# A change to a kernel

A Trainium2 kernel in raw Bass. Each change is traced through the code before it is run; then its result is given, and at the end why.

## The inputs

From the reference program:

~~~python
kernel_name = 'mk_flamingo_gated_d1_seqx_r4_8be621'
~~~

The reference program's inputs, by name, type and shape:

~~~text
x: float32 [16, 128, 512]
ctx_1024: float32 [16, 128, 256]
fside_BxSx2_0: float32 [16, 128, 2]
g_xattn: float32 [1]
g_ffn: float32 [1]
L0_xattn_Wq: float32 [512, 512]
L0_xattn_Wkv: float32 [256, 1024]
L0_xattn_Wout: float32 [512, 512]
L0_xattn_bout: float32 [512]
L0_ffn_gate_w: float32 [16, 512]
L0_ffn_w1: float32 [16, 704, 512]
L0_ffn_w2: float32 [16, 512, 352]
L0_ffn_shared_w1: float32 [1408, 512]
L0_ffn_shared_w2: float32 [512, 704]
~~~

## The kernel

This version passes the check below. Parts that the changes do not touch are left out, as marked.

~~~python
# ... lines 1 to 3 stand in the diff
F32 = mybir.dt.float32
F32R = mybir.dt.float32r
I32 = mybir.dt.int32
U32 = mybir.dt.uint32
ALU = mybir.AluOpType
ACT = mybir.ActivationFunctionType
AX = mybir.AxisListType
P = 128
BATCHES = 16
D = 512
DC = D // P
CTX = 256
CC = CTX // P
HEADS = 32
HD = D // HEADS
ANG = 8
GROUPS = 8
TOKENS = BATCHES * P
EXPERTS = 16
TOPK = 6
WIDTH = 352
WC = [(0, 128), (128, 128), (256, 96)]
SHARED = 2
BLOCK = 128
SLOTS = 2
# ... lines 29 to 36 stand in the diff
EPS = 1e-5
SCALE = HD ** -0.5
TWO_PI = 6.283185307179586
TWO_PI_HI = 6.28125
NEWTON = 3
RSQRT_BITS = 1597463007.0
ROUND = 12582912.0
# ... lines 44 to 55 left out
def constants():
    import numpy as np
# ... lines 58 to 73 left out
def need(eng, sem, value):
    if isinstance(value, int) and value <= 0:
        return
    eng.wait_ge(sem, value)
def waits_apart(eng, passed, *waits):
    for sem, v in waits:
        need(eng, sem, v)
    if any(not isinstance(v, int) for _, v in waits):
        eng.sem_inc(passed, 1)
class Chain:
    def __init__(self, eng, sem, per, block):
        self.eng, self.sem, self.per, self.base, self.k = eng, sem, per, block * per, 0
# ... lines 86 to 88 left out
    def sync(self, passed=None, *others):
        if passed:
            waits_apart(self.eng, passed, (self.sem, self.base + self.k), *others)
        else:
            need(self.eng, self.sem, self.base + self.k)
    def end(self):
        assert self.k == self.per, (self.k, self.per)
def rounds(eng, blocks, depth, peeled, one_round):
    def place(r, k):
# ... lines 98 to 105 left out
def build(nc, x, ctx_t, pos, wq, wkv, wout, bout, gates, gate_w, w1, w2, cf, out):
    rows = nc.dram_tensor("expert_rows", (ROWS, ROW), F32, kind="Internal").ap()
    y_rows = nc.dram_tensor("y_rows", (BLOCKS * BLOCK, D), F32, kind="Internal").ap()
    x1_rows = nc.dram_tensor("x1_rows", (BATCHES, P, D), F32, kind="Internal").ap()
    x2_rows = nc.dram_tensor("x2_rows", (BATCHES, P, D), F32, kind="Internal").ap()
    table_dram = nc.dram_tensor("block_table", (BLOCKS, T_N), I32, kind="Internal").ap()
    with ExitStack() as whole:
# ... lines 113 to 118 left out
        def sem(name):
            return whole.enter_context(nc.semaphore(name))
        bank = [whole.enter_context(nc.psum_tensor(f"bank{i}", [P, 512], F32)) for i in range(8)]
        w1_raw, w2_raw = sb(whole, "w1_raw", [P, DC, 2 * WIDTH]), sb(whole, "w2_raw", [P, 3, D])
        w1_hi, w1_lo = ([[sb(whole, f"w1_{part}_{d}_{half}", [P, SLOTS * WIDTH], F32R) for half in range(2)]
                         for d in range(DC)] for part in ("hi", "lo"))
        w2_hi, w2_lo = ([sb(whole, f"w2_{part}_{c}", [P, SLOTS * D], F32R) for c in range(3)] for part in ("hi", "lo"))
        const = sb(whole, "const", [P, C_N])
        table = sb(whole, "table", [1, T_N * BLOCKS], I32)
        ends_i = sb(whole, "ends_i", [P, EXPERTS], I32)
        pad_at = sb(whole, "pad_at", [P, EXPERTS], I32)
        table_p = sb(whole, "table_p", [P, T_N], I32)
        slots_all, y_step = sb(whole, "slots_all", [P, BATCHES * 8]), sb(whole, "y_step", [P, EXPERTS])
        tanh2 = sb(whole, "tanh2", [P, 2])
        ident = const[:, C_ID:C_ID + P]
        w1_in, w2_in = sem("w1_in"), sem("w2_in")
        w_hi_made, w1_made, w2_made = sem("w_hi_made"), sem("w1_made"), sem("w2_made")
        h_mm, y_mm = sem("h_mm"), sem("y_mm")
# ... lines 137 to 143 stand in the diff
        def split_w1(pool, e):
            s = slice(e % SLOTS * WIDTH, (e % SLOTS + 1) * WIDTH)
            halves = [slice(0, WIDTH), slice(WIDTH, 2 * WIDTH)]
            pool.wait_ge(w1_in, 16 * (e + 1))
            for d in range(DC):
                for half in range(2):
                    nc.gpsimd.tensor_copy(w1_hi[d][half][:, s], w1_raw[:, d, halves[half]]).then_inc(w_hi_made, 1)
            for d in range(DC):
                pool.wait_ge(w_hi_made, 11 * e + 2 * d + 2)
                for half in range(2):
                    nc.gpsimd.tensor_tensor(w1_lo[d][half][:, s], w1_raw[:, d, halves[half]],
                                            w1_hi[d][half][:, s].bitcast(F32), ALU.subtract).then_inc(w1_made, 1)
        def split_w2(pool, e):
            s = slice(e % SLOTS * D, (e % SLOTS + 1) * D)
            pool.wait_ge(w2_in, 32 * (e + 1))
            for c, (_, m) in enumerate(WC):
                nc.gpsimd.tensor_copy(w2_hi[c][0:m, s], w2_raw[0:m, c, :]).then_inc(w_hi_made, 1)
            pool.wait_ge(w_hi_made, 11 * (e + 1))
            for c, (_, m) in enumerate(WC):
                nc.gpsimd.tensor_tensor(w2_lo[c][0:m, s], w2_raw[0:m, c, :], w2_hi[c][0:m, s].bitcast(F32),
                                        ALU.subtract).then_inc(w2_made, 1)
        def load_after_split(pool, e):
            pool.wait_ge(w1_made, 8 * e)
            pool.wait_ge(w2_made, 3 * e)
            load_w(nc.gpsimd, e)
        phase_a(nc, sb, sem, bank, const, ident, table, table_dram, table_p, table_in, ends_i, pad_at, pads_out,
                slots_all, y_step, tanh2, scattered, load_w, split_w1, split_w2, load_after_split, twice,
                x, ctx_t, pos, wq, wkv, wout, bout, gates, gate_w, cf, rows, x1_rows, x2_rows)
        phase_b(nc, sb, sem, bank, const, ident, table, table_in, ends_i, pad_at, pads_out, slots_all, y_step, tanh2,
                scattered, split_w1, split_w2, load_after_split, w1_hi, w1_lo, w2_hi, w2_lo, w1_made, w2_made, h_mm, y_mm,
                rows, y_rows, x1_rows, x2_rows, out)
def phase_a(nc, sb, sem, bank, const, ident, table, table_dram, table_p, table_in, ends_i, pad_at, pads_out,
            slots_all, y_step, tanh2, scattered, load_w, split_w1, split_w2, load_after_split, twice,
            x, ctx_t, pos, wq, wkv, wout, bout, gates, gate_w, cf, rows, x1_rows, x2_rows):
    with ExitStack() as st:
# ... lines 179 to 236 left out
        cnt, nblk, ends, past, past_end = (t(n, [P, EXPERTS]) for n in ("cnt", "nblk", "ends", "past", "past_end"))
        over, ends3 = (w[:].rearrange("p a b -> p (a b)")[:, 0:256].rearrange("p (a b) -> p a b", a=EXPERTS) for w in soft)
        tb = t("tb", [P, 8])
# ... lines 240 to 286 left out
        def _(sp):
# ... lines 288 to 294 left out
            def first_pads(experts):
                for e in experts:
                    first = sp.value_load(pad_at[0:1, e:e + 1], min_val=e * CAP, max_val=e * CAP + TOKENS)
                    sp.dma_start(rows[bass.ds(first, P), :], pad_zeros).then_inc(pads_out[0], 16)
            def one_round(at):
                if at(LOAD):
                    b, j, n = at(LOAD)
                    waits_apart(sp, passed_sp, (xn_done, b - 1))
                    if not (isinstance(b, int) and b == 0):
                        sp.dma_start(x_sb[j][:], x[b]).then_inc(x_in[j], 16)
                    waits_apart(sp, passed_sp, (c_lo_done, b))
# ... lines 306 to 314 left out
                if at(PLACE):
                    b, j, n = at(PLACE)
                    waits_apart(sp, passed_sp, (x1_done, b + 1))
                    sp.dma_start(x1_rows[b], x1[:]).then_inc(x1_out, 16)
                    waits_apart(sp, passed_sp, (row_done, b + 1))
                    sp.dma_start(x2_rows[b], row[j][:, 0:D]).then_inc(x2_out[j], 16)
                    if isinstance(b, int) and b == BATCHES - 1:
# ... lines 322 to 325 left out
                        sp.dma_start(table_dram, table_p[0:BLOCKS, :]).then_inc(table_out, 16)
                        first_pads(range(2, 4))
                        sp.wait_ge(table_out, 16)
                        sp.dma_start(table[:], table_dram.rearrange("(a g) c -> a (g c)", a=1)).then_inc(table_in, 16)
            rounds(sp, BATCHES, DEPTH, PEELED, one_round)
            sp.wait_ge(x1_out, BATCHES * 16)
            for j in range(2):
                sp.wait_ge(x2_out[j], BATCHES // 2 * 16)
        @block.gpsimd
        def _(pool):
# ... lines 336 to 341 left out
            def pairs(out_t, cos, sin, chain, done, b):
# ... lines 343 to 347 left out
                g.tensor_tensor(o[:, :, 1], s[:, :, 0], c[:, :, 1], ALU.add).then_inc(done, 1)
            def rsqrt(stat, y, chain_sem, done, b):
# ... lines 350 to 356 left out
                for k in range(NEWTON):
# ... lines 358 to 361 left out
                    last = g.tensor_tensor(y[:], y[:], newt[:], ALU.mult)
# ... lines 363 to 365 left out
                    else:
                        last.then_inc(done, 1)
                ch.end()
            def scatter(b, j, n):
                waits_apart(pool, passed_p, (slot_done, b + 1), (wrow_done, b + 1))
                for k in range(TOPK):
                    g.indirect_dma_start(rows, bass.IndirectOffsetOnAxis(slots[j][:, k:k + 1], 0), row[j][:], None)\
                        .then_inc(scattered[j], 16)
# ... lines 374 to 382 left out
            def one_round(at):
# ... lines 384 to 391 left out
                if at(LOAD):
                    b, j, n = at(LOAD)
                    waits_apart(pool, passed_p, (var1, b + 1), (xn_done, b))
                    rsqrt(mean1, rstd1, newton1, rstd1_done, b)
                if at(TAIL):
                    b, j, n = at(TAIL)
                    waits_apart(pool, passed_p, (var2, b + 1), (row_done, b))
                    rsqrt(mean2, rstd2, newton2, rstd2_done, b)
                if at(PLACE):
                    if isinstance(at(PLACE)[0], int) and at(PLACE)[0] == BATCHES - 1:
                        pool.wait_ge(pv_mm, GROUPS * BATCHES)
# ... lines 403 to 408 left out
        def _(act):
# ... lines 410 to 424 left out
            def attend(at, u):
                if at(ATTEND):
# ... lines 427 to 429 left out
                    for h in range(4):
                        last = a.activation(soft[u % 2][:, h, :], bank[2 + u % 2][:, h * P:(h + 1) * P], ACT.Exp,
                                            bias=smax[u % 2][:, h:h + 1])
                    last.then_inc(exp_done, 1)
# ... lines 434 to 511 left out
        def _(pe):
            def three(dst, lhs, rhs, chunks, lhs_at, rhs_at):
                n = 0
                for c in range(chunks):
                    for l, r in ((0, 0), (0, 1), (1, 0)):
                        last = nc.tensor.matmul(dst, lhs_at(lhs[l], c), rhs_at(rhs[r], c),
# ... lines 518 to 520 left out
            def four_transposes(dst, src):
                for c in range(DC):
                    last = nc.tensor.transpose(dst[:, c * P:(c + 1) * P], src[:, c * P:(c + 1) * P], ident)
# ... lines 524 to 527 left out
            def score_pair(at, u):
                if at(ATTEND):
# ... lines 530 to 534 left out
                    for c in range(2):
                        for w in (u, u + 1):
                            r, ch = 32 * (w % 4), 2 * (w // 4) + c
                            last = nc.tensor.matmul(bank[2 + w % 2][:, c * 2 * P:(c + 1) * 2 * P],
# ... lines 539 to 541 left out
                            if c == 1:
                                last.then_inc(score_mm, 1)
            def probs(at, u):
                of, v = earlier(at, u, 1)
                if of:
# ... lines 547 to 549 left out
                    for h in range(4):
                        last = nc.tensor.transpose(bank[4 + v % 2][:, h * P:(h + 1) * P], soft[v % 2][:, h, :], ident)
                    last.then_inc(prob_mm, 1)
            def values(at, u):
                of, v = earlier(at, u, 2)
                if of:
# ... lines 556 to 563 left out
                    for i in range(4):
                        h = (2 * (v // 4) + i // 2) * 8 + (v % 4) * 2 + i % 2
                        last = nc.tensor.matmul(bank[6 + v // 4][32 * i:32 * i + HD + 1, (v % 4) * P:(v % 4 + 1) * P],
                                                v_one[j][:, h, :], soft_t[v % 2][:, i, :], start=True, stop=True)
                    last.then_inc(pv_mm, 1)
# ... lines 569 to 607 left out
            def project_out(half, b, j, n):
# ... lines 609 to 612 left out
                for c in (2 * half, 2 * half + 1):
                    for l, r in ((0, 0), (0, 1), (1, 0)):
                        last = nc.tensor.matmul(bank[1][:], at_parts[l][:, c, :], o_w[r][:, c, :],
                                                start=(c == 0 and l == 0 and r == 0), stop=(c == DC - 1 and l == 1))
                if half == 1:
                    last.then_inc(o_mm, 1)
# ... lines 619 to 622 left out
            def gate_logits(b, j, n):
# ... lines 624 to 626 left out
                for c in range(DC):
                    nc.tensor.matmul(gate_cols, x2_hi[:, c, :], gate_both[:, c, :], start=(c == 0), stop=False)
                    last = nc.tensor.matmul(gate_cols[:, 0:EXPERTS], x2_lo[:, c, :], gate_hi[:, c, :],
                                            start=False, stop=(c == DC - 1))
                last.then_inc(gate_mm, 1)
# ... lines 632 to 640 left out
            def count():
                pe.wait_ge(seen_done, BATCHES)
# ... lines 643 to 675 left out
        def _(dve):
            v = nc.vector
            def first_angles():
# ... lines 679 to 685 left out
                v.tensor_scalar(ang[:, 1], ang[:, 0], TWO_PI / 4, None, ALU.add).then_inc(angles, 1)
                dve.wait_ge(angles, 3)
                v.tensor_scalar(turn[:], ang[:], 1 / TWO_PI, ROUND, ALU.mult, ALU.add).then_inc(angles, 1)
                dve.wait_ge(angles, 4)
                v.tensor_scalar(turn[:], turn[:], -ROUND, None, ALU.add).then_inc(angles, 1)
# ... lines 691 to 694 left out
                v.scalar_tensor_tensor(out=turn[:], in0=turn[:], scalar=-(TWO_PI - TWO_PI_HI), in1=ang[:],
                                       op0=ALU.mult, op1=ALU.add).then_inc(angles, 1)
# ... lines 697 to 721 left out
            def rotate(src, cos_o, sin_o, b, done):
                s4 = src.rearrange("p (h a c) -> p h a c", h=HEADS, c=2)
                for k, dst in ((1, cos_o), (0, sin_o)):
                    one = sincos[:, k, bass.ds(b, 1), :].rearrange("p o a -> p (o a)")
                    last = v.tensor_tensor(dst[:].rearrange("p (h a c) -> p h a c", h=HEADS, c=2), s4,
                                           one[:, None, :, None].to_broadcast([P, HEADS, ANG, 2]), ALU.mult)
                    last.then_inc(done, 1)
            def load(u, b, j, n):
                if u == 3:
                    dve.wait_ge(x_in[j], 16 * (n + 1))
                    v.bn_stats(stats[:], x_sb[j][:]).then_inc(stats1_done, 1)
                    waits_apart(dve, passed_v, (stats1_done, b + 1), (xn_done, b))
# ... lines 734 to 761 left out
            def normalised_row(b, j, n):
# ... lines 763 to 766 left out
                v.tensor_scalar(row[j][:, 0:D].rearrange("p (q c e) -> p c q e", q=4, c=DC),
                                x1[:].rearrange("p (c q e) -> p c q e", c=DC, q=4), mean2[:, 0:1], rstd2[:, 0:1],
                                ALU.subtract, ALU.mult).then_inc(row_done, 1)
            def tail(u, b, j, n, ch):
                if u in (0, 2):
# ... lines 772 to 777 left out
                    for c in range(2):
                        src, scale = (w.rearrange("p (v a c e) -> p v a c e", v=4, a=2, c=2)[:, :, c]
                                      for w in (bank[6 + k][:], rsum[:, 16 * k:16 * k + 16]))
                        last = v.tensor_tensor(
# ... lines 782 to 785 left out
                        else:
                            last.then_inc(attn_done if k else half_read, 1)
# ... lines 788 to 796 left out
            def residual(b, j, n, ch):
# ... lines 798 to 800 left out
                v.scalar_tensor_tensor(out=x1[:], in0=proj, scalar=tanh2[:, 0:1], in1=x_res[:],
                                       op0=ALU.mult, op1=ALU.add).then_inc(x1_done, 1)
# ... lines 803 to 807 left out
            def gate(u, b, j, n, ch):
# ... lines 809 to 813 left out
                if u == 1:
# ... lines 815 to 821 left out
                    v.tensor_scalar(gneg[:], gmax[:], -1.0, None, ALU.mult).then_inc(gneg_done, 1)
                if u == 3:
# ... lines 824 to 838 left out
                    v.tensor_reduce(mask[:], pick[:].rearrange("p k e -> p e k"), AX.X, ALU.add).then_inc(mask_done, 1)
                    dve.wait_ge(mask_done, b + 1)
                    v.scalar_tensor_tensor(out=row[j][:, ROW_W:ROW_W + EXPERTS], in0=prob[:], scalar=tanh2[:, 1:2],
                                           in1=mask[:], op0=ALU.mult, op1=ALU.mult).then_inc(wrow_done, 1)
                    ch.end()
            def place(b, j, n):
# ... lines 845 to 848 left out
                v.tensor_tensor(seen[:], seen[:], mask[:], ALU.add).then_inc(seen_done, 1)
                ch.sync()
                ch.step(v.tensor_tensor(pick_slot[:], pick[:], slot_e[:, None, :].to_broadcast([P, TOPK, EXPERTS]),
                                        ALU.mult))
                ch.sync()
                ch.step(v.tensor_reduce(slot_f[:, 0:TOPK], pick_slot[:], AX.X, ALU.add))
                ch.sync()
                need(dve, scattered[j], 16 * TOPK * n)
                v.tensor_copy(slots[j][:], slot_f[:]).then_inc(slot_done, 1)
                v.tensor_copy(slots_all[:, bass.ds(b * 8, 8)], slot_f[:]).then_inc(slots_kept, 1)
                ch.end()
            def block_table():
                last = [0]
                def link(ins):
                    last[0] += 1
                    ins.then_inc(table_chain, 1)
                    dve.wait_ge(table_chain, last[0])
                dve.wait_ge(count_mm, 1)
                link(v.tensor_copy(cnt[:], rank_cols))
                v.tensor_tensor(pad_at[:], cnt[:], const[:, C_CAP:C_CAP + EXPERTS], ALU.add).then_inc(pads_done, 1)
                link(v.tensor_tensor(over, cnt[:, :, None].to_broadcast([P, EXPERTS, 16]),
                                     const[:, None, C_THR:C_THR + 16].to_broadcast([P, EXPERTS, 16]), ALU.is_gt))
                link(v.tensor_reduce(nblk[:], over, AX.X, ALU.add))
                link(v.tensor_scalar(nblk[:], nblk[:], 1.0, None, ALU.max))
                link(v.tensor_scalar(y_step[:], nblk[:], float(BLOCK), float(-CAP), ALU.mult, ALU.add))
                link(v.tensor_tensor(ends3, nblk[:, None, :].to_broadcast([P, EXPERTS, EXPERTS]),
                                     const[:, C_TRI:C_TRI + 256].rearrange("p (a c) -> p a c", a=EXPERTS), ALU.mult))
                link(v.tensor_reduce(ends[:], ends3, AX.X, ALU.add))
# ... lines 877 to 883 stand in the diff
                link(v.tensor_scalar(tb[:, 3:4], tb[:, 0:1], float(EXPERTS), float(BLOCK), ALU.is_lt, ALU.mult))
                link(v.tensor_tensor(tb[:, 4:5], tb[:, 2:3], tb[:, 3:4], ALU.mult))
                link(v.tensor_scalar(tb[:, 5:6], tb[:, 0:1], float(EXPERTS), None, ALU.is_ge))
                link(v.scalar_tensor_tensor(out=tb[:, 5:6], in0=tb[:, 5:6], scalar=const[:, C_DUMP:C_DUMP + 1],
                                            in1=tb[:, 4:5], op0=ALU.mult, op1=ALU.add))
                link(v.scalar_tensor_tensor(out=table_p[:, T_ROW:T_ROW + 1], in0=tb[:, 0:1], scalar=float(CAP),
                                            in1=tb[:, 5:6], op0=ALU.mult, op1=ALU.add))
                link(v.tensor_scalar(tb[:, 6:7], tb[:, 0:1], float(EXPERTS - 1), None, ALU.min))
# ... lines 892 to 899 stand in the diff
                gate_ch = Chain(dve, chain_gate, GATE_STEPS, at(PLACE)[0]) if at(PLACE) else None
                for u in range(GROUPS):
                    if at(TAIL) and u == 3:
                        tail(u, *at(TAIL), ch)
                    if at(ATTEND):
                        attend(u, *at(ATTEND))
# ... lines 906 to 918 left out
                    if at(PLACE) and u == 6:
                        place(*at(PLACE))
                        if isinstance(at(PLACE)[0], int) and at(PLACE)[0] == BATCHES - 1:
# ... lines 922 to 924 left out
                    if all(at(k) is None or isinstance(at(k)[0], int) for k in (LOAD, PROJECT)):
                        first_work(at, u)
            rounds(dve, BATCHES, DEPTH, PEELED, one_round)
def phase_b(nc, sb, sem, bank, const, ident, table, table_in, ends_i, pad_at, pads_out, slots_all, y_step, tanh2,
            scattered, split_w1, split_w2, load_after_split, w1_hi, w1_lo, w2_hi, w2_lo, w1_made, w2_made, h_mm, y_mm,
            rows, y_rows, x1_rows, x2_rows, out):
    with ExitStack() as st:
        def two(name, shape, dt=F32):
            return [sb(st, f"{name}{j}", shape, dt) for j in range(2)]
        xr = two("xr", [P, D])
        xw = two("xw", [P, EXPERTS])
        x_t = sb(st, "x_t", [P, DC, P])
        pad_row = sb(st, "pad_row", [P, ROW])
        x_hi, x_lo = two("x_hi", [P, DC, P], F32R), two("x_lo", [P, DC, P], F32R)
        row_w = two("row_w", [P, 1])
        silu, act = two("silu", [P, WIDTH]), two("act", [P, 3 * P])
        a_hi, a_lo = two("a_hi", [P, 3, P], F32R), two("a_lo", [P, 3, P], F32R)
        y = two("y", [P, D])
        x1_t, gath = two("x1_t", [P, D]), two("gath", [P, TOPK, D])
        tree, comb, o_t = sb(st, "tree", [P, 3, D]), two("comb", [P, D]), two("o_t", [P, D])
        past, y_slots = sb(st, "past_ce", [P, BATCHES * 8]), sb(st, "y_slots", [P, BATCHES * 8], U32)
        y_blocks = y_rows.rearrange("(g p) n -> g p n", p=P)
        x_in = [sem(f"xr_in{j}") for j in range(2)]
        xw_in = [sem(f"xw_in{j}") for j in range(2)]
        y_out = [sem(f"y_out{j}") for j in range(2)]
        x1_in = [sem(f"x1_in{j}") for j in range(2)]
        gathered = [sem(f"gathered{j}") for j in range(2)]
        o_out = [sem(f"o_out{j}") for j in range(2)]
        x_turned, x_hi_done, x_lo_done, meta_done = (
            sem(n) for n in ("x_turned", "xe_hi_done", "xe_lo_done", "meta_done"))
        silu_done, act_done, a_mm, a_hi_done, a_lo_done, y_done = (
            sem(n) for n in ("silu_done", "act_done", "a_mm", "a_hi_done", "a_lo_done", "y_done"))
        pad_zero, act_zero, tree_chain, comb_done = sem("pad_zero"), sem("act_zero"), sem("tree_chain"), sem("comb_done")
# ... lines 958 to 966 stand in the diff
            def looped(k, r):
                return lambda d: (2 * k + (r + d), (r + d) % 2, k + (r + d) // 2)
            for i in range(0, LOOP_FROM):
                one_step(i, static(i))
            with eng.Fori(LOOP_FROM // 2, LOOP_TO // 2) as k:
                for r in range(2):
# ... lines 973 to 995 stand in the diff
            def pads(experts):
                for e in experts:
                    first = sp.value_load(pad_at[0:1, e:e + 1], min_val=e * CAP, max_val=e * CAP + TOKENS)
                    sp.dma_start(rows[bass.ds(first, P), :], pad_row[:]).then_inc(pads_out[e // 4], 16)
            def first_row(g):
                return sp.value_load(table[0:1, bass.ds(g * T_N + T_ROW, 1)], min_val=0, max_val=ROWS - BLOCK)
            def quarters(j, of):
                for q in range(4):
# ... lines 1004 to 1067 stand in the diff
                    nc.gpsimd.tensor_scalar(past[:], slots_all[:], float(e * CAP), y_step[:, e - 1:e],
                                            ALU.is_ge, ALU.mult).then_inc(slot_chain, 1)
                    pool.wait_ge(slot_chain, 2 * n + 1)
# ... lines 1071 to 1093 stand in the diff
                    nc.gpsimd.indirect_dma_start(gath[b % 2][:, k, :], None, y_rows,
                                                 bass.IndirectOffsetOnAxis(y_slots[:, b * 8 + k:b * 8 + k + 1], 0))\
                        .then_inc(gathered[b % 2], 16)
        @block.scalar
        def _(act_e):
            a = nc.scalar
            def y_out_of_psum(t, j, n):
                act_e.wait_ge(y_mm, t + 1)
                need(act_e, y_out[j], 16 * n)
                a.activation(y[j][:], y_bank[:], ACT.Copy).then_inc(y_done, 1)
            def x_high(t, j, n, before):
                act_e.wait_ge(x_turned, t + 1)
                need(act_e, h_mm, before)
                a.activation(x_hi[j][:], x_t[:], ACT.Copy).then_inc(x_hi_done, 1)
            def a_high(g, j, n):
                act_e.wait_ge(a_mm, g + 1)
                need(act_e, y_mm, g - 1)
                a.activation(a_hi[j][:].rearrange("p c n -> p (c n)"), a_bank[:, 0:3 * P], ACT.Copy)\
                    .then_inc(a_hi_done, 1)
            def gate(g, j, n):
                act_e.wait_ge(h_mm, g + 1)
                need(act_e, act_done, g - 1)
                a.activation(silu[j][:], g_bank[:, 0:WIDTH], ACT.Silu).then_inc(silu_done, 1)
            def one_step(i, at):
                if i == 0:
# ... lines 1119 to 1128 stand in the diff
                if live(i, -1):
                    a_high(*at(-1))
                if live(i, 0):
                    gate(*at(0))
            steps(act_e, one_step)
        @block.tensor
        def _(pe):
# ... lines 1136 to 1155 stand in the diff
                    for xx, w in ((x_hi, w1_hi), (x_hi, w1_lo), (x_lo, w1_hi)):
                        for half, to in enumerate((g_bank, u_bank)):
                            last = nc.tensor.matmul(to[:, 0:WIDTH], xx[jt][:, d, :], w[d][half][:, cols],
                                                    start=(d == 0 and xx is x_hi and w is w1_hi),
                                                    stop=(d == DC - 1 and xx is x_lo))
                    if d == 1:
                        next_w2(i, at)
                last.then_inc(h_mm, 1)
            def transpose_act(g, j, n):
                pe.wait_ge(act_done, g + 1)
                need(pe, a_lo_done, g)
                for c in range(3):
                    last = nc.tensor.transpose(a_bank[:, c * P:(c + 1) * P], act[j][:, c * P:(c + 1) * P], ident)
                last.then_inc(a_mm, 1)
            def down(i, at):
                g, j, n = at(-2)
                t, jt, nt = tile(i, at, -2)
                if routed(i, -2):
# ... lines 1174 to 1190 stand in the diff
                                                start=(first and c == 0 and k == 0),
                                                stop=(final and c == 2 and k == 2))
# ... lines 1193 to 1199 stand in the diff
                else:
                    next_w1(i, at)
                if live(i, -1):
                    transpose_act(*at(-1))
                if live(i, 0):
                    up(i, at)
            steps(pe, one_step)
        @block.vector
# ... lines 1208 to 1216 stand in the diff
                need(dve, x_lo_done, t)
                v.transpose(x_t[:].rearrange("p c (i t) -> p i c t", i=4),
                            xr[j][:].rearrange("p (i c e) -> p i c e", i=4, c=DC)).then_inc(x_turned, 1)
            def x_low(t, j, n):
                dve.wait_ge(x_hi_done, t + 1)
                v.tensor_tensor(x_lo[j][:], x_t[:], x_hi[j][:].bitcast(F32), ALU.subtract).then_inc(x_lo_done, 1)
            def a_low(g, j, n):
                dve.wait_ge(a_hi_done, g + 1)
                v.tensor_tensor(a_lo[j][:].rearrange("p c n -> p (c n)"), a_bank[:, 0:3 * P],
                                a_hi[j][:].rearrange("p c n -> p (c n)").bitcast(F32), ALU.subtract)\
                    .then_inc(a_lo_done, 1)
            def gated(i, at):
# ... lines 1229 to 1236 stand in the diff
                                       op0=ALU.mult, op1=ALU.mult).then_inc(act_done, 1)
            def combine_rows(b):
                j = b % 2
                dve.wait_ge(gathered[j], 16 * TOPK * (b // 2 + 1))
                need(dve, comb_done, b)
# ... lines 1242 to 1248 stand in the diff
                dve.wait_ge(tree_chain, links + 3)
# ... lines 1250 to 1267 stand in the diff
                    if routed(i, 1):
                        meta(*at(1))
# ... lines 1270 to 1275 stand in the diff
                    gated(i, at)
                if i is not None and i in sum_at:
                    combine(sum_at[i])
                if i is not None and i + 1 in sum_at:
                    combine_rows(sum_at[i + 1])
            steps(dve, one_step)
def kernel(**inputs):
    import numpy as np
    import concourse.bacc as bacc
    from concourse.bass_utils import run_bass_kernel_spmd
# ... lines 1286 to 1290 left out
    s1 = arr("L0_ffn_shared_w1").reshape(2, SHARED, WIDTH, D).transpose(1, 0, 2, 3).reshape(SHARED, 2 * WIDTH, D)
    w1 = np.concatenate([w1, s1]).transpose(0, 2, 1)
    w1 = np.ascontiguousarray(w1.reshape(-1, DC, P, 2 * WIDTH).transpose(0, 2, 1, 3))
    w2 = arr("L0_ffn_w2")
    s2 = arr("L0_ffn_shared_w2").reshape(D, SHARED, WIDTH).transpose(1, 0, 2)
    w2t = np.concatenate([w2, s2]).transpose(0, 2, 1)
    w2p = np.zeros((w2t.shape[0], 3 * P, D), w2t.dtype)
    w2p[:, :WIDTH] = w2t
# ... lines 1299 to 1319 left out
~~~

## The check

Each version is built for the chip and then run in the instruction-level simulator with its race detector on. The run must end, and the outputs must be finite and agree with the reference within bounds. A version can fail by a data race, a semaphore race, a deadlock, NaN or inf, wrong values, a read of memory that it has not written, or a refusal by the build. The simulator fills memory that was never written with NaN and refuses most reads of bytes that still belong to an earlier tile.

## Change 1, to the kernel above

~~~diff
--- before.py
+++ after.py
@@ -1,3 +1,4 @@
+import math
 from contextlib import ExitStack
 import concourse.bass as bass
 from concourse import mybir
@@ -29,8 +30,11 @@
 CAP = TOKENS + BLOCK
 ROWS = EXPERTS * CAP + 2 * BLOCK
 BLOCKS = TOKENS * TOPK // BLOCK + EXPERTS - 1
-TILES = BLOCKS + BATCHES
+EARLY = 4
+ROUTED_END = EARLY + BLOCKS
+TILES = ROUTED_END + BATCHES
 STEPS = BLOCKS + SHARED * BATCHES
+PLACES = [EXPERTS, *range(EXPERTS), EXPERTS + 1, EXPERTS]
 ROW_W = D
 ROW = D + EXPERTS
 T_EXPERT, T_ROW, T_W1, T_W2, T_N = 0, 1, 2, 3, 4
@@ -137,7 +141,8 @@
         table_in = sem("table_in")
         pads_out = [sem(f"pads_out{k}") for k in range(EXPERTS // 4)]
         scattered = [sem(f"scattered{j}") for j in range(2)]
-        def load_w(eng, e):
+        def load_w(eng, place):
+            e = PLACES[place]
             eng.dma_start(w1_raw[:], w1[e]).then_inc(w1_in, 16)
             eng.dma_start(w2_raw[:, 0:2, :], w2[e, 0:2].rearrange("c p n -> p c n")).then_inc(w2_in, 16)
             eng.dma_start(w2_raw[0:96, 2, :], w2[e, 2, 0:96]).then_inc(w2_in, 16)
@@ -877,7 +882,7 @@
                 block_no = const[:, C_P:C_P + 1]
                 link(v.tensor_scalar(past[:], ends[:], block_no, None, ALU.is_le))
                 link(v.tensor_tensor(past_end[:], past[:], ends[:], ALU.mult))
-                link(v.tensor_copy(ends_i[:], ends[:]))
+                link(v.tensor_scalar(ends_i[:], ends[:], float(EARLY), None, ALU.add))
                 link(v.tensor_reduce(tb[:, 0:1], past[:], AX.X, ALU.add))
                 link(v.tensor_reduce(tb[:, 1:2], past_end[:], AX.X, ALU.max))
                 link(v.tensor_tensor(tb[:, 2:3], block_no, tb[:, 1:2], ALU.subtract))
@@ -892,8 +897,8 @@
                 link(v.tensor_copy(table_p[:, T_EXPERT:T_EXPERT + 1], tb[:, 6:7]))
                 link(v.tensor_tensor(past_end[:], past[:], const[:, C_TURN:C_TURN + EXPERTS], ALU.mult))
                 link(v.tensor_reduce(tb[:, 7:8], past_end[:, 0:EXPERTS - 1], AX.X, ALU.add))
-                link(v.tensor_scalar(table_p[:, T_W1:T_W1 + 1], tb[:, 7:8], float(WIDTH), None, ALU.mult))
-                v.tensor_scalar(table_p[:, T_W2:T_W2 + 1], tb[:, 7:8], float(D), None, ALU.mult)\
+                link(v.tensor_scalar(table_p[:, T_W1:T_W1 + 1], tb[:, 7:8], float(-WIDTH), float(WIDTH), ALU.mult, ALU.add))
+                v.tensor_scalar(table_p[:, T_W2:T_W2 + 1], tb[:, 7:8], float(-D), float(D), ALU.mult, ALU.add)\
                     .then_inc(table_done, 1)
             def one_round(at):
                 ch = Chain(dve, chain_tail, TAIL_STEPS, at(TAIL)[0]) if at(TAIL) else None
@@ -958,9 +963,9 @@
         slot_chain = sem("slot_chain")
         passed, passed_pool, passed_dve = sem("passed"), sem("passed_pool"), sem("passed_dve")
         g_bank, u_bank, a_bank, y_bank = bank[1:5]
-        y_banks = (bank[5], bank[6], bank[4])
+        y_banks = (bank[5], bank[6], bank[7], bank[0], bank[4])
         block = st.enter_context(nc.Block())
-        LOOP_FROM, LOOP_TO = 4, (BLOCKS - 4) // 2 * 2
+        LOOP_FROM, LOOP_TO = EARLY + 4, (ROUTED_END - 4) // 2 * 2
         def steps(eng, one_step):
             def static(i):
                 return lambda d: (i + d, (i + d) % 2, (i + d) // 2)
@@ -973,23 +978,29 @@
                     one_step(None, looped(k, r))
             for i in range(LOOP_TO, STEPS + 2):
                 one_step(i, static(i))
-        finish_at = {min(BLOCKS + SHARED * (b + 1) + (5 - b // 4), STEPS + 1): b
-                     for b in range(BATCHES)}
+        work = [(k, 0, True, True) for k in range(EARLY)] + [(g, None, True, True) for g in range(EARLY, ROUTED_END)]
+        for b in range(BATCHES):
+            halves = (1,) if b < EARLY else (0, 1)
+            work += [(ROUTED_END + b, half, half == halves[0], half == halves[-1]) for half in halves]
+        assert len(work) == STEPS
+        last_step = {t: i for i, (t, half, first, final) in enumerate(work)}
+        def sums_ready(b):
+            return ROUTED_END + 5 + math.ceil((14 * b - 5) / 10)
+        finish_at = {min(max(last_step[ROUTED_END + b] + 3, sums_ready(b) + 1), STEPS + 1): b for b in range(BATCHES)}
         sum_at = {finish_at_step - 1 - (b >= BATCHES - 2): b for finish_at_step, b in finish_at.items()}
-        def tile_of(i):
-            return i if i < BLOCKS else BLOCKS + (i - BLOCKS) // SHARED
-        def starts_tile(i, d):
-            return i is None or (0 <= i + d < STEPS and (i + d < BLOCKS or (i + d - BLOCKS) % SHARED == 0))
-        def ends_tile(i, d):
-            return i is None or (0 <= i + d < STEPS and (i + d < BLOCKS or (i + d - BLOCKS) % SHARED == SHARED - 1))
+        assert len(finish_at) == len(sum_at) == BATCHES
         def live(i, d):
             return i is None or 0 <= i + d < STEPS
         def routed(i, d):
-            return i is None or i + d < BLOCKS
+            return i is None or EARLY <= i + d < ROUTED_END
+        def early(i, d):
+            return i is not None and 0 <= i + d < EARLY
+        def starts_tile(i, d):
+            return i is None or (0 <= i + d < STEPS and work[i + d][2])
         def tile(i, at, d):
-            if i is None or i + d < BLOCKS:
+            if i is None:
                 return at(d)
-            t = tile_of(i + d)
+            t = work[i + d][0]
             return t, t % 2, t // 2
         @block.sync
         def _(sp):
@@ -1004,64 +1015,83 @@
                     sp.dma_start(xr[j][32 * q:32 * q + 32, :].rearrange("t (i n) -> t i n", i=4),
                                  of[:, P * q:P * (q + 1)].rearrange("(i t) n -> t i n", t=32)).then_inc(x_in[j], 16)
             def load(t, j, n):
-                if isinstance(t, int) and t >= BLOCKS:
-                    sp.wait_ge(x_turned, t - 1)
-                    quarters(j, x2_rows[t - BLOCKS])
+                if isinstance(t, int) and not EARLY <= t < ROUTED_END:
+                    need(sp, x_turned, t - 1)
+                    quarters(j, x2_rows[t if t < EARLY else t - ROUTED_END])
                     return
-                first = first_row(t)
-                waits_apart(sp, passed, (x_turned, t - 1), (meta_done, t - 1))
+                first = first_row(t - EARLY)
+                waits_apart(sp, passed, (x_turned, t - 1), (meta_done, t - 1 - EARLY))
                 quarters(j, rows[bass.ds(first, P), 0:D])
                 sp.dma_start(xw[j][:], rows[bass.ds(first, P), D:ROW]).then_inc(xw_in[j], 16)
             def store(t, j, n):
                 waits_apart(sp, passed, (y_done, t + 1))
-                sp.dma_start(y_blocks[t], y[j][:]).then_inc(y_out[j], 16)
+                to = x1_rows[t] if isinstance(t, int) and t < EARLY else y_blocks[t - EARLY]
+                sp.dma_start(to, y[j][:]).then_inc(y_out[j], 16)
+            def load_x1_early(b):
+                need(sp, y_done, b - 1)
+                sp.dma_start(x1_t[b % 2][:], x1_rows[b]).then_inc(x1_in[b % 2], 16)
             def load_x1(b):
                 need(sp, comb_done, b - 1)
+                if b < EARLY:
+                    sp.wait_ge(y_out[b % 2], 16 * (b // 2 + 1))
                 sp.dma_start(x1_t[b % 2][:], x1_rows[b]).then_inc(x1_in[b % 2], 16)
-            sp.wait_ge(table_in, 16)
-            for k in range(2):
-                sp.wait_ge(scattered[k], 16 * TOPK * BATCHES // 2)
-            sp.wait_ge(pads_out[0], 16 * 4)
             for t in range(2):
                 load(t, t, 0)
-            sp.wait_ge(pad_zero, 1)
-            for e in range(2):
-                sp.dma_start(rows[EXPERTS * CAP + e * BLOCK:EXPERTS * CAP + (e + 1) * BLOCK, :], pad_row[:])\
-                    .then_inc(pads_out[0], 16)
+            for b in range(2):
+                load_x1_early(b)
+            def rows_complete():
+                sp.wait_ge(table_in, 16)
+                for k in range(2):
+                    sp.wait_ge(scattered[k], 16 * TOPK * BATCHES // 2)
+                sp.wait_ge(pads_out[0], 16 * 4)
+            def dump_pads():
+                sp.wait_ge(pad_zero, 1)
+                for e in range(2):
+                    sp.dma_start(rows[EXPERTS * CAP + e * BLOCK:EXPERTS * CAP + (e + 1) * BLOCK, :], pad_row[:])\
+                        .then_inc(pads_out[0], 16)
             def one_step(i, at):
                 if i == 0:
                     load(2, 0, 1)
-                if i is not None and i < 3:
-                    pads(range(4 * i + 4, 4 * i + 8))
+                if i == EARLY - 3:
+                    rows_complete()
+                if i is not None and EARLY - 2 <= i < EARLY + 1:
+                    k = i - EARLY + 3
+                    pads(range(4 * k, 4 * k + 4))
+                if i == EARLY:
                     sp.wait_ge(pads_out[0], 16 * 6)
-                    if i > 0:
-                        sp.wait_ge(pads_out[i], 16 * 4)
-                if i == 3:
+                    sp.wait_ge(pads_out[1], 16 * 4)
+                if i == EARLY + 1:
+                    sp.wait_ge(pads_out[2], 16 * 4)
+                if i == EARLY + 2:
                     sp.wait_ge(pads_out[3], 16 * 4)
-                if live(i, -2) and routed(i, -2):
+                if live(i, -2) and (routed(i, -2) or early(i, -2)):
                     store(*at(-2))
+                    if early(i, -2) and early(i, 0):
+                        load_x1_early(i)
                 if i is None or starts_tile(i, 1):
                     t, j, n = tile(i, at, 1)
                     if not isinstance(t, int):
                         load(*at(3))
                     elif t + 2 < TILES:
                         load(t + 2, j, n + 1)
+                if i == EARLY - 2:
+                    dump_pads()
                 if i is not None and i + 1 in sum_at:
                     load_x1(sum_at[i + 1])
                 if i is not None and i in finish_at:
                     b = finish_at[i]
-                    sp.wait_ge(y_done, BLOCKS + b + 1)
+                    sp.wait_ge(y_done, ROUTED_END + b + 1)
                     sp.dma_start(out[b], o_t[b % 2][:]).then_inc(o_out[b % 2], 16)
             steps(sp, one_step)
             for j in range(2):
                 sp.wait_ge(o_out[j], 16 * BATCHES // 2)
         @block.gpsimd
         def _(pool):
+            for j in range(2):
+                nc.gpsimd.memset(act[j][:], 0.0).then_inc(act_zero, 1)
             for k in range(2):
                 pool.wait_ge(scattered[k], 16 * TOPK * BATCHES // 2)
             nc.gpsimd.memset(pad_row[:], 0.0).then_inc(pad_zero, 1)
-            for j in range(2):
-                nc.gpsimd.memset(act[j][:], 0.0).then_inc(act_zero, 1)
             def find_rows_of_y():
                 for n, e in enumerate(range(EXPERTS - 1, 0, -1)):
                     need(pool, slot_chain, 2 * n)
@@ -1071,23 +1101,28 @@
                     nc.gpsimd.tensor_tensor(slots_all[:], slots_all[:], past[:], ALU.add).then_inc(slot_chain, 1)
                 pool.wait_ge(slot_chain, 2 * (EXPERTS - 1))
                 nc.gpsimd.tensor_copy(y_slots[:], slots_all[:]).then_inc(slot_chain, 1)
-            for e in range(2, EXPERTS + SHARED):
-                if e == 4:
+            for place in range(2, len(PLACES)):
+                if place == 5:
                     find_rows_of_y()
-                last = BLOCKS if e == EXPERTS + SHARED - 1 else \
-                    pool.value_load(ends_i[0:1, e - 2:e - 1], min_val=1, max_val=BLOCKS)
+                before = PLACES[place - 2]
+                if place == 2:
+                    last = EARLY
+                elif before == EXPERTS - 1:
+                    last = ROUTED_END
+                else:
+                    last = pool.value_load(ends_i[0:1, before:before + 1], min_val=EARLY + 1, max_val=ROUTED_END)
                 waits_apart(pool, passed_pool, (h_mm, last))
-                split_w1(pool, e)
+                split_w1(pool, place)
                 waits_apart(pool, passed_pool, (y_mm, last))
-                split_w2(pool, e)
-                if e + 1 < EXPERTS + SHARED:
-                    load_after_split(pool, e + 1)
+                split_w2(pool, place)
+                if place + 1 < len(PLACES):
+                    load_after_split(pool, place + 1)
             pool.wait_ge(slot_chain, 2 * EXPERTS - 1)
             for j in range(2):
-                pool.wait_ge(y_out[j], 16 * ((BLOCKS + 1 - j) // 2))
+                pool.wait_ge(y_out[j], 16 * (EARLY // 2 + (BLOCKS + 1 - j) // 2))
             for b in range(BATCHES):
                 if b == 1:
-                    pool.wait_ge(h_mm, BLOCKS + 4)
+                    pool.wait_ge(h_mm, ROUTED_END + 2)
                 if b >= 2:
                     pool.wait_ge(tree_chain, 3 * (b - 2) + 1)
                 for k in range(TOPK):
@@ -1119,10 +1154,10 @@
                     x_high(0, 0, 0, 0)
                 if starts_tile(i, 1):
                     t, j, n = tile(i, at, 1)
-                    if not isinstance(t, int) or t - 1 < BLOCKS:
+                    if not isinstance(t, int):
                         before = t - 1
                     else:
-                        before = BLOCKS + SHARED * (t - 1 - BLOCKS)
+                        before = last_step[t - 2] + 1 if t >= 2 else 0
                     x_high(t, j, n, before)
                 if live(i, -2) and routed(i, -2):
                     y_out_of_psum(*at(-2))
@@ -1136,20 +1171,26 @@
             w1_reg, w2_reg = pe.alloc_register("w1_columns"), pe.alloc_register("w2_columns")
             def next_w1(i, at):
                 if live(i, 0) and routed(i, 0):
-                    pe.reg_load(w1_reg, table[0:1, bass.ds(at(0)[0] * T_N + T_W1, 1)])
+                    if i == EARLY:
+                        pe.wait_ge(table_in, 16)
+                    pe.reg_load(w1_reg, table[0:1, bass.ds((at(0)[0] - EARLY) * T_N + T_W1, 1)])
             def next_w2(i, at):
                 if live(i, -1) and routed(i, -1):
-                    pe.reg_load(w2_reg, table[0:1, bass.ds(at(-1)[0] * T_N + T_W2, 1)])
+                    pe.reg_load(w2_reg, table[0:1, bass.ds((at(-1)[0] - EARLY) * T_N + T_W2, 1)])
             def up(i, at):
                 g, j, n = at(0)
                 t, jt, nt = tile(i, at, 0)
                 if routed(i, 0):
                     cols = bass.ds(pe.snap(w1_reg, min_val=0, max_val=WIDTH), WIDTH)
                 else:
-                    s = (i - BLOCKS) % SHARED
+                    s = work[i][1]
                     cols = slice(s * WIDTH, (s + 1) * WIDTH)
-                    if t == BLOCKS:
-                        pe.wait_ge(w1_made, 8 * (EXPERTS + s + 1))
+                    if i == 0:
+                        pe.wait_ge(w1_made, 8)
+                    if i == ROUTED_END:
+                        pe.wait_ge(w1_made, 8 * (len(PLACES) - 1))
+                    if t == ROUTED_END + EARLY:
+                        pe.wait_ge(w1_made, 8 * len(PLACES))
                 pe.wait_ge(x_lo_done, t + 1)
                 need(pe, act_done, g)
                 for d in range(DC):
@@ -1174,17 +1215,21 @@
                     cols = bass.ds(pe.snap(w2_reg, min_val=0, max_val=D), D)
                     first = final = True
                 else:
-                    s = (i - 2 - BLOCKS) % SHARED
+                    t, s, first, final = work[i - 2]
                     cols = slice(s * D, (s + 1) * D)
-                    if t == BLOCKS:
-                        pe.wait_ge(w2_made, 3 * (EXPERTS + s + 1))
-                    first, final = s == 0, s == SHARED - 1
+                    if i - 2 == 0:
+                        pe.wait_ge(w2_made, 3)
+                    if i - 2 == ROUTED_END:
+                        pe.wait_ge(w2_made, 3 * (len(PLACES) - 1))
+                    if t == ROUTED_END + EARLY:
+                        pe.wait_ge(w2_made, 3 * len(PLACES))
                 pe.wait_ge(a_lo_done, g + 1)
-                if routed(i, -2):
+                alone = routed(i, -2) or early(i, -2)
+                if alone:
                     need(pe, y_done, t)
                 elif first:
-                    need(pe, y_done, t - 2)
-                to = y_bank if routed(i, -2) else y_banks[(t - BLOCKS) % 3]
+                    need(pe, y_done, t - 4)
+                to = y_bank if alone else y_banks[(t - ROUTED_END) % 5]
                 for c, (_, m) in enumerate(WC):
                     for k, (l, w) in enumerate(((a_hi, w2_hi), (a_hi, w2_lo), (a_lo, w2_hi))):
                         last = nc.tensor.matmul(to[:], l[j][0:m, c, :], w[c][0:m, cols],
@@ -1193,7 +1238,6 @@
                     if c == 0:
                         next_w1(i, at)
                 last.then_inc(y_mm, 1)
-            pe.wait_ge(table_in, 16)
             def one_step(i, at):
                 if live(i, -2):
                     down(i, at)
@@ -1208,9 +1252,11 @@
         def _(dve):
             v = nc.vector
             def meta(t, j, n):
-                e = dve.value_load(table[0:1, bass.ds(t * T_N + T_EXPERT, 1)], min_val=0, max_val=EXPERTS - 1)
-                waits_apart(dve, passed_dve, (act_done, t - 1), (w1_made, 8 * (e + 1)))
-                dve.wait_ge(xw_in[j], 16 * (n + 1))
+                if isinstance(t, int) and t == EARLY:
+                    dve.wait_ge(table_in, 16)
+                e = dve.value_load(table[0:1, bass.ds((t - EARLY) * T_N + T_EXPERT, 1)], min_val=0, max_val=EXPERTS - 1)
+                waits_apart(dve, passed_dve, (act_done, t - 1), (w1_made, 8 * (e + 2)))
+                dve.wait_ge(xw_in[j], 16 * (n - EARLY // 2 + 1))
                 v.tensor_copy(row_w[j][:], xw[j][:, bass.ds(e, 1)]).then_inc(meta_done, 1)
             def turn_x(t, j, n):
                 dve.wait_ge(x_in[j], 4 * 16 * (n + 1))
@@ -1229,8 +1275,8 @@
                 g, j, n = at(0)
                 scale = row_w[j][:, 0:1] if routed(i, 0) else tanh2[:, 1:2]
                 if routed(i, 0):
-                    e = dve.value_load(table[0:1, bass.ds(g * T_N + T_EXPERT, 1)], min_val=0, max_val=EXPERTS - 1)
-                    waits_apart(dve, passed_dve, (w2_made, 3 * (e + 1)), (meta_done, g + 1))
+                    e = dve.value_load(table[0:1, bass.ds((g - EARLY) * T_N + T_EXPERT, 1)], min_val=0, max_val=EXPERTS - 1)
+                    waits_apart(dve, passed_dve, (w2_made, 3 * (e + 2)), (meta_done, g - EARLY + 1))
                 dve.wait_ge(silu_done, g + 1)
                 need(dve, a_mm, g - 1)
                 v.scalar_tensor_tensor(out=act[j][:, 0:WIDTH], in0=silu[j][:], scalar=scale, in1=u_bank[:, 0:WIDTH],
@@ -1242,7 +1288,7 @@
                 v.tensor_tensor(tree[:], gath[j][:, 0:3, :], gath[j][:, 3:6, :], ALU.add).then_inc(tree_chain, 1)
             def combine(b):
                 j, links = b % 2, 3 * b
-                dve.wait_ge(x1_in[j], 16 * (b // 2 + 1))
+                dve.wait_ge(x1_in[j], 16 * (EARLY // 2 + b // 2 + 1))
                 dve.wait_ge(tree_chain, links + 1)
                 v.tensor_tensor(tree[:, 0, :], tree[:, 0, :], tree[:, 1, :], ALU.add).then_inc(tree_chain, 1)
                 v.tensor_tensor(tree[:, 2, :], tree[:, 2, :], x1_t[j][:], ALU.add).then_inc(tree_chain, 1)
@@ -1250,18 +1296,21 @@
                 v.tensor_tensor(comb[j][:], tree[:, 0, :], tree[:, 2, :], ALU.add).then_inc(comb_done, 1)
             def finish(b):
                 j = b % 2
-                dve.wait_ge(y_mm, BLOCKS + SHARED * (b + 1))
+                dve.wait_ge(y_mm, last_step[ROUTED_END + b] + 1)
                 dve.wait_ge(comb_done, b + 1)
                 need(dve, o_out[j], 16 * (b // 2))
-                v.tensor_tensor(o_t[j][:], y_banks[b % 3][:], comb[j][:], ALU.add).then_inc(y_done, 1)
-            dve.wait_ge(table_in, 16)
+                v.tensor_tensor(o_t[j][:], y_banks[b % 5][:], comb[j][:], ALU.add).then_inc(y_done, 1)
+            def add_early(k, j, n):
+                dve.wait_ge(y_mm, k + 1)
+                dve.wait_ge(x1_in[j], 16 * (n + 1))
+                need(dve, y_out[j], 16 * n)
+                v.tensor_tensor(y[j][:], y_bank[:], x1_t[j][:], ALU.add).then_inc(y_done, 1)
             dve.wait_ge(act_zero, 2)
             def one_step(i, at):
                 if i is not None and i in finish_at and i != STEPS:
                     finish(finish_at[i])
                 if i == 0:
                     turn_x(0, 0, 0)
-                    meta(0, 0, 0)
                     x_low(0, 0, 0)
                 if starts_tile(i, 1):
                     turn_x(*tile(i, at, 1))
@@ -1270,6 +1319,8 @@
                     x_low(*tile(i, at, 1))
                 if live(i, -1):
                     a_low(*at(-1))
+                if early(i, -2):
+                    add_early(*at(-2))
                 if i == STEPS:
                     finish(finish_at[i])
                 if live(i, 0):
~~~

### Trace

1. The diff in order.
- Constants: `EARLY = 4`, `ROUTED_END` = 4 + 111 = 115, `TILES` = 131, `STEPS` = 143. `PLACES` has 19 entries.
- `load_w` takes a place and maps it to an expert.
- `ends_i` gains 4. The weight columns become WIDTH − WIDTH·turn and D − D·turn.
- `y_banks` becomes banks 5, 6, 7, 0, 4. The loop runs over steps 8 to 110.
- `work`, `last_step`, `finish_at` and `sum_at` are rebuilt.
- SP: tiles 0-3 load from `x2_rows` and store to `x1_rows`. Pad writes move from steps 0-2 to steps 2-4, and `rows_complete` and `dump_pads` move into the steps. `load_x1_early` is new.
- Pool: the `act` memsets move ahead of the `scattered` wait. The split loop runs over places, and the final waits change.
- ACT: new `before` for `x_high`.
- PE: new `w1_made` and `w2_made` thresholds, `y_done` waits and five banks. `table_in` is waited for at step 4.
- DVE: table indices shift by 4, `add_early` is new, and `x1_in` counts shift.

2. Do weight slots match the columns? Slot = place % 2. Place 0 is expert 16 in slot 0, and expert e is at place e+1. Expert 0 is in slot 1, with column WIDTH − 0 = WIDTH. Expert 1 is in slot 0, column 0. Place 17 is expert 17 in slot 1, and place 18 is expert 16 in slot 0. `work` gives half 0 to steps 0-3, half 1 to tiles 115-118, and both to tiles 119 on. The columns agree, taking the elided `C_TURN` as the alternating table it was.

3. Can a split overwrite weights in use? Place 2 waits `h_mm >= 4`, `y_mm >= 4`. Place 3 waits ends[0]+4. Place 17 waits for expert 14's end, and place 18 waits 115. Readers: `meta` waits `w1_made >= 8*(e+2)`, which is 16 for expert 0, places 0 and 1. Step 115 waits 8·18, and tile 119 waits 8·19. Place 18 depends only on steps before 115 and on load 18, so there is no cycle. The w2 thresholds follow the same pattern.

4. The tail schedule. Last steps are 115, 116, 117, 118, then 2b+112. Finishes fall at 121, 122, 124, 125, 127, 128, 129, 131, 132, 134, 135, 137, 139, 141, 143, 144: sixteen distinct values. Sums fall at 120, 121, 123, 124, 126, 127, 128, 130, 131, 133, 134, 136, 138, 140, 141, 142, also distinct. Both asserts hold. Tile 120's first `down` runs at step 123 and needs `y_done >= 116`, which is `finish(0)` at step 121. Tile 130's runs at 143 and needs `finish(10)`, at 135. Neither waits on its own successor.

5. Can `y_done` be raised by ACT and DVE in either order? Tile 4's ACT copy waits `y_mm >= 5`, and PE's step-4 `down` needs `y_done >= 4`, so all four `add_early` increments come first. `finish(0)` comes on DVE after `a_low` of step 119. That needs ACT's `a_high(119)`, behind the copy of tile 114 in ACT's queue, whose increment fires when the copy completes; ACT is strict FIFO by the Trainium skill's tensor engine page. Bank 4 for tile 119 needs `y_done >= 115`, so no routed output is overwritten.

6. Early output. `load_x1_early(2)` needs `y_done >= 1`, so x1_t[0] has been read by `add_early(0)`. `store(0)` waits `y_done >= 1`, after the x1 read landed. `load_x1(0)` waits `y_out[0] >= 16`. Stores on one `y_out` are serial because each new y[j] waits `16*n`, so that wait is unambiguous. Combine's `x1_in` count is 16·(2 + b//2 + 1), two early loads per buffer. The final `y_out` counts are 2+56 and 2+55, matching tiles 4-114 by parity.

7. x operands. `x_high` for t ≥ 2 waits `last_step[t-2] + 1`; for t = 121 that is 121+1 = 122, tile 119's last step being 120 gives 121. Correction: `t-2` is 119, so the value is 121, which frees the same x_hi buffer. `xw_in` for tile 4 is 16·(2−2+1) = 16, its first load.

8. Row loads against pads. Step i loads tile i+3, block i−1. Block 0 loads at step 1 just after `rows_complete`. Each expert owns at least one block (`nblk` maxed with 1), so block 4, at step 5, touches experts ≤ 4, and `pads_out[1]` was waited for at step 4. Pads 8-11 are waited for at step 5, pads 12-15 at step 6. The destination rows are therefore ready.

9. Source of those pads: who zeroes `pad_row` before it is read? `pads` issues `sp.dma_start(rows[bass.ds(first, P), :], pad_row[:])`. The only write is Pool's `memset(pad_row[:], 0.0).then_inc(pad_zero, 1)`, and the only wait on `pad_zero` is now in `dump_pads`. Walking SP: before the steps it does load(0), load(1) and two x1 loads. Step 0 does load(2), load(3). Step 1 does `rows_complete()` and load(4). At step 2, `EARLY - 2 <= i` holds with k = 1, so `pads(range(4, 8))` is issued at the top of the step. `if i == EARLY - 2: dump_pads()` is in the same step but below the pads, the store and the load. The four pad DMAs therefore precede `sp.wait_ge(pad_zero, 1)`. Formerly that wait stood ahead of `one_step`.

10. Does some other chain order the memset before step 2? `rows_complete` waits `table_in`, `scattered` and `pads_out[0] >= 64`. Those come from DMAs of the first phase; Pool waits on the same `scattered` counts separately before its memset, which gives SP nothing about the memset. SP also waits `x_turned` up to 3. DVE's start waits `act_zero >= 2`, and those memsets now stand before Pool's `scattered` wait and the `pad_row` memset. Turning tile 2 at DVE's step 1 follows from work on tiles 0 and 1, which uses place 0 weights through PE's `w1_made >= 8`. Places from 2 on are split after the `pad_row` memset, but the first DVE wait on place 2 is `w1_made >= 24`, for expert 1 at a later step. Expert 0's wait is 16, and `meta` for tile 4 comes at DVE step 3 anyway. The first phase's elided lines cannot order a memset in this phase's Pool program. No printed increment after the memset reaches SP in time.

11. What would the run see? The memset probably finishes earlier in time, since Pool needs only the scatters while SP also waits `table_in` and `x_turned`. Values would then be right and no NaN appears, but the Pool write and the SP DMA read of the same SBUF bytes have no semaphore between them. SP and Pool are independent instruction streams, ordered only by semaphores by the Trainium skill's architecture overview.

12. Remaining places. PE waits `table_in` at step 4 inside `next_w1` before its first table load; step 5's `next_w2` follows it. DVE waits at tile 4 in `meta`. Pool's `ends_i` was written in the first phase. Banks 0 and 7 have no other printed user in the second phase. The new tensor_scalar forms are ordinary DVE operations.

13. Weighing: the slots, counts, banks and tail schedule close. The `pad_row` read at SP step 2 without a `pad_zero` wait is present on every schedule and is the only fault found. The forecast is that the race detector reports a race between the Pool memset and the pad DMA.

Verdict before the run: it fails with a data race (chance of passing: 7 in 100).

### Result

The version failed with a data race.

~~~text
RaceCondition: Single-core race (core 0)
READ(pad_row) without proper synchronization with prior op WRITE(pad_row) which is Pool instruction #612, but this READ is only synchronized with Pool instructions through #611. The current op is SDMA packets on HWDGE queue of SP (qSPDynamicHW) engines 0,1,2,3,4,5,6,7,8,9,10,11,12,13,14,15 (#117 on engine 0).
Prior Instruction I-5722 :  PL Memset wait:S[scattered1]>=768 out=[dt.float32@pad_row_set:[[528, 128], [1, 528]]] mode=Const constant=0  update:S[pad_zero]++1
Current Instruction I-4964 :  SP DMACopy out=[dt.float32@expert_rows_set:R[SP_tmp_4962][[528, 128], [1, 528]], R64[SP_bcreg1_lo:SP_bcreg1_hi]] in=[dt.float32@pad_row_set:[[528, 128], [1, 528]], R64[SP_bcreg1_lo:SP_bcreg1_hi]] queue=qSPDynamicHW mode=Copy oob_is_err=True cce_op=AluOpType.bypass single_packet=False ant_dge_precooked=True  update:S[pads_out1]+=16
~~~

## Trying a fix

Steps 9 and 10 of the trace found this fault. Pool #612, the memset that raises pad_zero, is the write. SP DMACopy I-4964, raising pads_out1, is the first of `pads(range(4, 8))`, issued at step 2 above `dump_pads` and its pad_zero wait.

~~~diff
--- before.py
+++ after.py
@@ -1041,4 +1041,5 @@
                 load_x1_early(b)
             def rows_complete():
+                sp.wait_ge(pad_zero, 1)
                 sp.wait_ge(table_in, 16)
                 for k in range(2):
@@ -1046,5 +1047,4 @@
                 sp.wait_ge(pads_out[0], 16 * 4)
             def dump_pads():
-                sp.wait_ge(pad_zero, 1)
                 for e in range(2):
                     sp.dma_start(rows[EXPERTS * CAP + e * BLOCK:EXPERTS * CAP + (e + 1) * BLOCK, :], pad_row[:])\
~~~

SP now waits for pad_zero in rows_complete at step 1, ahead of every read of pad_row, in pads and in dump_pads. Pool's memset needs only the first phase's scatters, whose counts rows_complete waits for anyway, so no cycle arises. No count or buffer changes. The risk left is a second fault later in the run, such as in the gathers or the tail schedule, or in left-out lines; the printed counts close. Chance of passing: 85 in 100.

The patched version passed the check.

The run confirms that the race is gone and that no fault hidden behind it shows in the simulator; the patched version was not run on a chip. It cures the fault and keeps the whole change. The wait sits one step earlier than needed, so `load(4)` at step 1, which does not read `pad_row`, also follows the memset. The head of step 2, above `pads`, would serve too.

## Why change 1 failed

The deciding rule, from the Trainium skill's architecture overview, is that engines are ordered only by semaphores: Pool's wait on `scattered` gives SP no knowledge of what Pool does next. In the original kernel `sp.wait_ge(pad_zero, 1)` stood ahead of `one_step`. The race exists on a chip too. Whether stale bytes, which go only into padding rows, would spoil the output is not run and not settled.

The trace in hindsight. The forecast of the trace was right. Step 9 decided it, and step 10 closed the indirect chains, which "through #611" bears out. One slip in step 1: "The loop runs over steps 8 to 110" should be 8 to 109, because `LOOP_TO` is 110 and the static steps resume there. It has no effect on the finding. Step 7 wrote 122 and corrected it in place to 121. Step 2 assumed the left-out `C_TURN`. Step 11's "probably finishes earlier in time" is a guess that the message does not test. The patched version keeps the schedule, counts and banks that steps 2 to 8 closed, and its pass supports those closures in the simulator.

To carry over. When a one-time semaphore wait is moved from a queue's prologue into a helper called in a step, list every read of the buffer it guards, including those in the same step, and check that each is issued after the wait on that queue or is ordered after the guarded write by another chain of semaphores.
